# Residual moved into the expert tiles, with a token-contiguous output layout and a reworked final LayerNorm across the engines

A Trainium2 kernel in raw Bass, reviewed for correctness before it was run.

## The reference

~~~python
import numpy as np
import jax
import jax.numpy as jnp
def _softmax(x, axis=-1):
    return jax.nn.softmax(x, axis=axis)
def _gelu(x):
    return jax.nn.gelu(x, approximate=True)
def _silu(x):
    return jax.nn.silu(x)
def _sigmoid(x):
    return jax.nn.sigmoid(x)
def _layernorm(x, axis=-1, eps=1e-05):
    m = jnp.mean(x, axis=axis, keepdims=True)
    v = jnp.var(x, axis=axis, keepdims=True)
    return (x - m) / jnp.sqrt(v + eps)
def _scatter_add(tgt, idx, src, axis=0):
    return tgt.at[idx].add(src)
def _segment_sum(src, seg, n):
    return jax.ops.segment_sum(src, seg, n)
kernel_name = 'mk_seq_postln_d1_jaxref_r8_36a04b'
def setup_inputs(seed: int=0):
    np.random.seed(seed)
    _w = jnp.asarray
    def _L0_attn_setup():
        import jax, jax.numpy as jnp
        import numpy as np
        B, S, D_IN = (2, 256, 128)
        D_OUT, H, WINDOW = (128, 16, 64)
        HD = D_OUT // H
        key = jax.random.key(seed)
        k1, k2, k3, k4 = jax.random.split(key, 4)
        scale_in = 1.0 / np.sqrt(D_IN)
        scale_out = 1.0 / np.sqrt(D_OUT)
        return {'x': jax.random.normal(k1, (B, S, D_IN), dtype=jnp.float32), 'w_qkv': jax.random.normal(k2, (3 * D_OUT, D_IN), dtype=jnp.float32) * scale_in, 'w_out': jax.random.normal(k3, (D_OUT, D_OUT), dtype=jnp.float32) * scale_out, 'b_out': jax.random.normal(k4, (D_OUT,), dtype=jnp.float32) * scale_out}
    _L0_attn_in = _L0_attn_setup()
    def _L0_ffn_setup():
        import jax, jax.numpy as jnp
        import numpy as np
        B, S, H = (2, 128, 128)
        DFF = 256
        E = 8
        TOPK = 2
        def _expert_ffn(x, w1, b1, w2, b2, wg, bg, w3, b3):
            x1 = jnp.einsum('bsh,hf->bsf', x, w1) + b1
            x2 = jnp.einsum('bsh,hf->bsf', x, w2) + b2
            z = x1 * x2
            s = jax.nn.silu(jnp.einsum('bsf,fg->bsg', z, wg) + bg)
            return jnp.einsum('bsg,gh->bsh', s, w3) + b3
        key = jax.random.key(seed)
        ks = jax.random.split(key, 12)
        sc = 0.02
        return {'x': jax.random.normal(ks[0], (B, S, H), jnp.float32), 'gate_w': jax.random.normal(ks[1], (H, E), jnp.float32) * sc, 'gate_b': jnp.zeros((E,), jnp.float32), 'w1': jax.random.normal(ks[2], (E, H, DFF), jnp.float32) * sc, 'b1': jnp.zeros((E, DFF), jnp.float32), 'w2': jax.random.normal(ks[3], (E, H, DFF), jnp.float32) * sc, 'b2': jnp.zeros((E, DFF), jnp.float32), 'wg': jax.random.normal(ks[4], (E, DFF, DFF), jnp.float32) * sc, 'bg': jnp.zeros((E, DFF), jnp.float32), 'w3': jax.random.normal(ks[5], (E, DFF, H), jnp.float32) * sc, 'b3': jnp.zeros((E, H), jnp.float32)}
    _L0_ffn_in = _L0_ffn_setup()
    _d = {'L0_attn_x': _L0_attn_in['x'], 'L0_attn_w_qkv': _L0_attn_in['w_qkv'], 'L0_attn_w_out': _L0_attn_in['w_out'], 'L0_attn_b_out': _L0_attn_in['b_out'], 'L0_ffn_gate_w': _L0_ffn_in['gate_w'], 'L0_ffn_gate_b': _L0_ffn_in['gate_b'], 'L0_ffn_w1': _L0_ffn_in['w1'], 'L0_ffn_b1': _L0_ffn_in['b1'], 'L0_ffn_w2': _L0_ffn_in['w2'], 'L0_ffn_b2': _L0_ffn_in['b2'], 'L0_ffn_wg': _L0_ffn_in['wg'], 'L0_ffn_bg': _L0_ffn_in['bg'], 'L0_ffn_w3': _L0_ffn_in['w3'], 'L0_ffn_b3': _L0_ffn_in['b3']}
    _x0 = _d['L0_attn_x']
    _d['L0_attn_x'] = jax.random.normal(jax.random.fold_in(jax.random.key(seed), 1), (4, 512, 128), dtype=_x0.dtype)
    del _x0
    return _d
def reference(L0_attn_x, L0_attn_w_qkv, L0_attn_w_out, L0_attn_b_out, L0_ffn_gate_w, L0_ffn_gate_b, L0_ffn_w1, L0_ffn_b1, L0_ffn_w2, L0_ffn_b2, L0_ffn_wg, L0_ffn_bg, L0_ffn_w3, L0_ffn_b3):
    def _L0_attn_ref(x, w_qkv, w_out, b_out):
        import jax, jax.numpy as jnp
        import numpy as np
        B, S, D_IN = (2, 256, 128)
        D_OUT, H, WINDOW = (128, 16, 64)
        HD = D_OUT // H
        b, s, _ = x.shape
        qkv = jnp.einsum('bsi,oi->bso', x, w_qkv)
        q, k, v = jnp.split(qkv, 3, axis=-1)
        def heads(t):
            return t.reshape(b, s, H, HD).transpose(0, 2, 1, 3)
        q, k, v = (heads(q), heads(k), heads(v))
        scores = jnp.einsum('bhqd,bhkd->bhqk', q, k) / jnp.sqrt(jnp.asarray(HD, x.dtype))
        i = jnp.arange(s)[:, None]
        j = jnp.arange(s)[None, :]
        allowed = (j <= i) & (i - j < WINDOW)
        scores = jnp.where(allowed[None, None], scores, jnp.asarray(-jnp.inf, x.dtype))
        attn = jax.nn.softmax(scores, axis=-1)
        ctx = jnp.einsum('bhqk,bhkd->bhqd', attn, v)
        ctx = ctx.transpose(0, 2, 1, 3).reshape(b, s, D_OUT)
        return jnp.einsum('bso,po->bsp', ctx, w_out) + b_out
    def _L0_ffn_ref(x, gate_w, gate_b, w1, b1, w2, b2, wg, bg, w3, b3):
        import jax, jax.numpy as jnp
        import numpy as np
        B, S, H = (2, 128, 128)
        DFF = 256
        E = 8
        TOPK = 2
        def _expert_ffn(x, w1, b1, w2, b2, wg, bg, w3, b3):
            x1 = jnp.einsum('bsh,hf->bsf', x, w1) + b1
            x2 = jnp.einsum('bsh,hf->bsf', x, w2) + b2
            z = x1 * x2
            s = jax.nn.silu(jnp.einsum('bsf,fg->bsg', z, wg) + bg)
            return jnp.einsum('bsg,gh->bsh', s, w3) + b3
        logits = jnp.einsum('bsh,he->bse', x, gate_w) + gate_b
        topv, topi = jax.lax.top_k(logits, TOPK)
        probs = jax.nn.softmax(topv, axis=-1)
        out = jnp.zeros_like(x)
        for e in range(E):
            we = jnp.sum(probs * (topi == e), axis=-1)
            y = _expert_ffn(x, w1[e], b1[e], w2[e], b2[e], wg[e], bg[e], w3[e], b3[e])
            out = out + we[..., None] * y
        return out
    x = L0_attn_x
    x = _layernorm(x + _L0_attn_ref(x, L0_attn_w_qkv, L0_attn_w_out, L0_attn_b_out), axis=-1)
    x = _layernorm(x + _L0_ffn_ref(x, L0_ffn_gate_w, L0_ffn_gate_b, L0_ffn_w1, L0_ffn_b1, L0_ffn_w2, L0_ffn_b2, L0_ffn_wg, L0_ffn_bg, L0_ffn_w3, L0_ffn_b3), axis=-1)
    return x
_drawn_inputs = setup_inputs
def setup_inputs(seed=0):
    import zlib
    import numpy as np
    out = dict(_drawn_inputs(seed))
    spreads = {'L0_ffn_gate_b': (0.0, 0.1),
     'L0_ffn_b1': (0.0, 0.8),
     'L0_ffn_b2': (0.0, 0.8),
     'L0_ffn_bg': (0.0, 0.7),
     'L0_ffn_b3': (0.0, 0.8)}
    factors = {'L0_ffn_w1': 8.0, 'L0_ffn_w2': 8.0, 'L0_ffn_wg': 8.0, 'L0_ffn_w3': 4.668}
    for name, (base, spread) in spreads.items():
        noise = np.random.default_rng([zlib.crc32(name.encode()), seed]).standard_normal(out[name].shape)
        drawn = base * np.exp(spread * noise) if base else spread * noise
        out[name] = jnp.asarray(drawn.astype(out[name].dtype))
    for name, factor in factors.items():
        out[name] = (out[name] * factor).astype(out[name].dtype)
    return out
~~~

## The kernel before

This version passed the check below.

Parts that the change does not touch are left out, as marked.

~~~python
from contextlib import ExitStack
import concourse.bass as bass
from concourse import mybir
F32 = mybir.dt.float32
F32R = mybir.dt.float32r
BF16 = mybir.dt.bfloat16
I32 = mybir.dt.int32
U32 = mybir.dt.uint32
ALU = mybir.AluOpType
ACT = mybir.ActivationFunctionType
AX_X = mybir.AxisListType.X
P = 128
HEADS = 16
HD = 8
WINDOW = 64
QT = 64
UNIT = 256
HALO = WINDOW
KEYS = UNIT + HALO
WIN = UNIT // QT
MASKED = -1.0e30
EPS = 1e-5
ROW = P + 2
# ... lines 24 to 29 left out
def rounds(t, per):
    g, c = t
    return g * per + (c // 4 + 1) * per
def tile_count(n, per, add):
    g, c = n
    return g * (8 * per) + (c * per + add)
def tile_rounds(n, per):
    g, c = n
    return g * per + (c // 8 + 1) * per
# ... lines 39 to 49 left out
def moe_layer_program(nc, x, w_qkv, w_out, b_out, gate_w, gate_b, w1, b1, w2, b2, wg, bg, w3, b3, out):
    B, S, D = x.shape
    E, _, F = w1.shape
    TOKENS = B * S
    STEPS = TOKENS // P
    PER_BATCH = S // P
    UNITS = TOKENS // UNIT
    SCALE = float(HD) ** -0.5
    assert D == P and HEADS * HD == D and PER_BATCH == 4 and E == 8 == STEPS - 8 and F == 2 * P
    ASSIGNED = 2 * TOKENS
    TILES = ASSIGNED // P + E - 1
    REGION = TOKENS + P
    SPARE = E * REGION
    EARLY = STEPS - 4
    PADS = REGION - EARLY * P
    NOWHERE = 1 << 20
    x_rows = x.rearrange("b s d -> (b s) d")
    out_rows = out.rearrange("b s d -> (b s) d")
    q_scratch = nc.dram_tensor("q_scratch", (2, 2, P, UNIT), F32, kind="Internal").ap()
    k_scratch = nc.dram_tensor("k_scratch", (2, 2, P, KEYS), F32, kind="Internal").ap()
    routed = nc.dram_tensor("routed", (SPARE + P, ROW), F32, kind="Internal").ap()
    expert_out = nc.dram_tensor("expert_out", (ASSIGNED, D), F32, kind="Internal").ap()
    with ExitStack() as ctx:
        def sb(name, shape, dt=F32):
            return ctx.enter_context(nc.sbuf_tensor(name, shape, dt))
        def sem(name):
            return ctx.enter_context(nc.semaphore(name))
        bank = [ctx.enter_context(nc.psum_tensor(f"bank{i}", [P, 512], F32)) for i in range(8)]
        s_bank = bank[0:2]
        t_bank = bank[2:4]
        o_bank = bank[4]
        out_bank = bank[5]
# ... lines 82 to 119 left out
        probs = [[sb(f"probs{i}{a}", [P, HEADS * QT]) for a in range(2)] for i in range(2)]
        o_den = sb("o_den", [P, 2, 8])
        o_norm = sb("o_norm", [P, 2, 8, HD])
        oT = sb("oT", [QT, 2, 2, QT])
        res = sb("res", [P, P])
        stats = sb("stats", [P, 6])
        mean_var = sb("mean_var", [P, 2])
        inv_std = sb("inv_std", [P, 3])
        rows = [sb(f"rows{i}", [P, 2, ROW]) for i in range(4)]
        x1_all = sb("x1_all", [P, STEPS, P])
        x1T = sb("x1T", [P, P])
        logits = sb("logits", [P, E])
        best = sb("best", [P, 8])
        best_at = sb("best_at", [P, 8], U32)
        gap = sb("gap", [P, 4])
        chosen = sb("chosen", [P, 2, E])
        picked = sb("picked", [P, E], BF16)
        before = [sb(f"before{i}", [P, E], BF16) for i in range(2)]
        place_e = sb("place_e", [P, E])
# ... lines 139 to 209 left out
        actT_made = sem("actT_made")
        actT_ready = sem("actT_ready")
        down_made = sem("down_made")
        down_read = sem("down_read")
        y_ready = sem("y_ready")
        y_sent = [sem(f"y_sent{i}") for i in range(8)]
        all_sent = sem("all_sent")
        two_loaded = [sem(f"two_loaded{q}") for q in range(4)]
        end_chain = sem("end_chain")
        end_inv = sem("end_inv")
        end_sum = sem("end_sum")
        pool_sum = sem("pool_sum")
        out_ready = sem("out_ready")
        const_ready = sem("const_ready")
        zeros_ready = [sem(f"zeros_ready{i}") for i in range(2)]
        pool_const = sem("pool_const")
        dve_const = sem("dve_const")
        weights_T = sem("weights_T")
        weights_ready = sem("weights_ready")
        xb_ready = sem("xb_ready")
        x_loaded = [sem(f"x_loaded{i}") for i in range(2)]
# ... lines 231 to 254 left out
        o_ready = sem("o_ready")
        oT_made = sem("oT_made")
        oT_ready = sem("oT_ready")
        y_made = sem("y_made")
        res_chain = sem("res_chain")
        norm_chain = sem("norm_chain")
        x1_ready = sem("x1_ready")
        x1T_made = sem("x1T_made")
        x1T_ready = sem("x1T_ready")
        x1_kept = sem("x1_kept")
        logits_made = sem("logits_made")
        route_chain = sem("route_chain")
        gap_ready = sem("gap_ready")
        gap_exp = sem("gap_exp")
        weight_chain = sem("weight_chain")
        rank_made = sem("rank_made")
        place_chain = sem("place_chain")
        before_ready = sem("before_ready")
        scattered = [sem(f"scattered{i}") for i in range(4)]
        rows_free = [sem(f"rows_free{i}") for i in range(4)]
        done = sem("done")
        block = ctx.enter_context(nc.Block())
        FIRST, LAST = -3, STEPS + 2
# ... lines 278 to 289 left out
        def run_tiles(eng, slot):
# ... lines 291 to 294 left out
            with eng.Fori(0, loops) as g:
                for c in range(first, first + 8):
                    slot((g, c), None)
            for s in range(first + 8 * loops, TILES + 4):
                slot((0, s), s)
        def tile_value(eng, table, n, most):
            g, c = n
            at = table[0:1, c:c + 1] if isinstance(g, int) else table[0:1, bass.ds(g * 8 + c, 1)]
            return eng.value_load(at, min_val=0, max_val=most)
        def experts_at(engine, n, s):
            if not has(s, 0, TILES + 3):
                return {}
            g, c = n
            five = tile_expert[0:1, c:c + 5] if isinstance(g, int) else tile_expert[0:1, bass.ds(g * 8 + c, 5)]
            _, values = nc.values_load_multi_w_load_instructions(
                five[:, 0:5:2], engines=[engine], min_val=0, max_val=E - 1,
                skip_runtime_bounds_check_because="the table counts experts and is cut at the last")
            return {d: v for d, v in zip((4, 2, 0), values) if has(s, d, TILES - 1 + d)}
        def of_expert(w, e):
            part = w[:, bass.ds(e, 1)]
            return part.rearrange("p o a n -> p (o a n)") if len(part.shape) == 4 else part.rearrange("p o n -> p (o n)")
        def unit_at(t, d):
            g, c = t
            assert (c + d) % 2 == 0
            return g, (c + d) // 2
        def ucount(u, per, add):
            g, c = u
            return g * (2 * per) + (c * per + add)
        def pcount(u, per):
            g, c = u
            return g * per + (c // 2 + 1) * per
        POOL_PARTS = 2
        def stack_queries(eng, i, part):
            hh, dup = part // 2, part % 2
            return eng.dma_start(
                q_stack[i][64 * dup + hh:64 * dup + hh + 61:4, :, hh, :].bitcast(F32),
                q_scratch[i].rearrange("w (d h g) n -> h (w d) g n", d=HD, h=4)[hh])
        def store_keys(eng, i):
            return eng.dma_start(k_scratch[i].rearrange("w f n -> f w n"), k_parts[:, :, :].bitcast(F32))
        def stack_keys(eng, i, part):
            return eng.dma_start(k_stack[i][32 * part:32 * part + 32, :, :].bitcast(F32),
                                 k_scratch[i][part // 2].rearrange("(r g) n -> r g n", g=4))
        @block.sync
        def _(eng):
            wait_value = eng.alloc_register("wait_value")
            def load_unit(u):
                g, c = u
# ... lines 342 to 354 left out
            def slot(t, s):
# ... lines 356 to 395 left out
                if s is None:
                    e = t[0] * 4 + (t[1] - 4)
                    for c, w in enumerate((w1, w2)):
                        eng.dma_start(w_up[:, bass.ds(e, 1), c, :],
                                      w[bass.ds(e, 1)].rearrange("e h f -> h e f")).then_inc(experts_loaded, 16)
                    for held, w in ((w_gate, wg), (w_down, w3)):
                        eng.dma_start(held[:, bass.ds(e, 1), :, :].rearrange("p e c n -> p (e c) n"),
                                      w[bass.ds(e, 1)].rearrange("e (c p) n -> p (e c) n", p=P)).then_inc(experts_loaded, 16)
                if has(s, 4, STEPS + 2):
                    v = later(t, -4)
                    wait_apart(eng, wait_value, const_ready, scattered[v[1] % 4], rounds(v, 32))
                    eng.nop().then_inc(rows_free[v[1] % 4], 1)
                if s is not None and STEPS - 4 <= s < STEPS:
                    held, b = ((b_up[:, :, 0, :], b1), (b_up[:, :, 1, :], b2), (b_gate[:, :, :], bg),
                               (b_down[:, :, :], b3))[s - STEPS + 4]
                    eng.dma_start(held, b.unsqueeze(0).broadcast_to([P, *b.shape])).then_inc(experts_loaded, 16)
            run_slots(eng, slot)
            eng.wait_ge(table_chain, 13)
            eng.wait_ge(padded, 16 * E)
            eng.wait_ge(spare_written, 16)
            eng.wait_ge(x1_kept, STEPS)
            for i in range(4):
                eng.wait_ge(scattered[i], 32 * STEPS // 4)
            def load_tile(n):
                i = n[1] % 8
                at = tile_value(eng, tile_row, n, SPARE)
                wait(eng, y_sent[i], tile_rounds(later(n, -8), 16))
                eng.dma_start(tile_x[i][:, :], routed[bass.ds(at, P), :]).then_inc(tile_loaded[i], 16)
            def tile_slot(n, s):
                if s == -1:
                    for c in range(2):
                        load_tile((0, c))
                if has(s, -1, TILES - 4):
                    load_tile(later(n, 3))
            run_tiles(eng, tile_slot)
            eng.wait_ge(all_sent, 1)
            for q in range(4):
                eng.dma_start(y_two[:, 4 * q:4 * q + 4, :, :],
                              expert_out[1024 * q:1024 * q + 1024, :].rearrange("(t p k) d -> p t k d", p=P, k=2)).then_inc(two_loaded[q], 16)
            for q in range(4):
                if q < 3:
                    eng.wait_ge(out_ready, 4 * (q + 1))
                else:
                    eng.wait_ge(last_ready, 4)
                eng.dma_start(out_rows[512 * q:512 * q + 512, :].rearrange("(t p) d -> p t d", p=P),
                              out_all[:, 4 * q:4 * q + 4, :]).then_inc(done, 16)
            eng.wait_ge(done, 64)
        @block.gpsimd
        def _(eng):
            wait_value = eng.alloc_register("wait_value")
            n = [0]
            def step(ins):
                n[0] += 1
                ins.then_inc(pool_const, 1)
                eng.wait_ge(pool_const, n[0])
# ... lines 451 to 493 left out
            def key_slots(u):
# ... lines 495 to 497 left out
                eng.tensor_tensor(k_slots[i][:, 4:8, :],
                                  k_parts[:, 0, :].bitcast(F32).unsqueeze(1).to_broadcast([P, 4, KEYS]),
                                  slot_col[:, 4:8].unsqueeze(2).to_broadcast([P, 4, KEYS]),
                                  ALU.mult).then_inc(slots_high, 1)
            def normalise(t):
                i = t[1] % 4
                wait_apart(eng, wait_value, const_ready, res_chain, count(t, 3, 3))
                eng.tensor_scalar(inv_std[:, 0:1], mean_var[:, 1:2], EPS, None, ALU.add).then_inc(norm_chain, 1)
                wait_apart(eng, wait_value, const_ready, x1_ready, count(t, 2, 0))
                eng.tensor_scalar(inv_std[:, 1:2], mean_var[:, 0:1], -1.0, None, ALU.mult).then_inc(norm_chain, 1)
                wait(eng, rows_free[i], rounds(t, 1))
                eng.wait_ge(norm_chain, count(t, 3, 2))
                eng.tensor_tensor(inv_std[:, 2:3], inv_std[:, 0:1], minus_half[:, :], ALU.pow).then_inc(norm_chain, 1)
                wait_apart(eng, wait_value, const_ready, norm_chain, count(t, 3, 3))
                eng.tensor_scalar(rows[i][:, :, 0:P], res[:, :].unsqueeze(1).to_broadcast([P, 2, P]),
                                  inv_std[:, 1:2], inv_std[:, 2:3], ALU.add, ALU.mult).then_inc(x1_ready, 1)
                g, c = t
                dest = dest_i[:, c, :] if isinstance(g, int) else dest_i[:, bass.ds(g * 4 + c, 1), :].rearrange("p o k -> p (o k)")
                eng.tensor_copy(rows[i][:, :, P:P + 1].bitcast(I32).rearrange("p k o -> p (k o)"), dest).then_inc(x1_ready, 1)
            def gap_of_two(t):
                wait(eng, route_chain, count(t, 5, 3))
                wait(eng, weight_chain, count(t, 3, 0))
                eng.tensor_tensor(gap[:, 0:1], best[:, 1:2], best[:, 0:1], ALU.subtract).then_inc(gap_ready, 1)
            def weights_of_two(t):
                i = t[1] % 4
                wait_apart(eng, wait_value, const_ready, gap_exp, count(t, 1, 1))
                eng.tensor_scalar(gap[:, 2:3], gap[:, 1:2], 1.0, None, ALU.add).then_inc(weight_chain, 1)
                eng.wait_ge(weight_chain, count(t, 3, 1))
                eng.tensor_tensor(rows[i][:, 0, P + 1:ROW], gap[:, 2:3], minus_one[:, :], ALU.pow).then_inc(weight_chain, 1)
                eng.wait_ge(weight_chain, count(t, 3, 2))
                eng.tensor_tensor(rows[i][:, 1, P + 1:ROW], gap[:, 1:2], rows[i][:, 0, P + 1:ROW],
                                  ALU.mult).then_inc(weight_chain, 1)
            def scatter(t, picks=(0, 1)):
                i = t[1] % 4
# ... lines 532 to 536 left out
                for k in picks:
                    eng.indirect_dma_start(
                        routed, bass.IndirectOffsetOnAxis(ap=place[i][:, k:k + 1], axis=0),
                        rows[i][:, k, :], None, bounds_check=SPARE + P - 1, oob_is_err=False).then_inc(scattered[i], 16)
            def slot(t, s):
                if has(s, 4, STEPS):
# ... lines 543 to 569 left out
                    scatter(later(t, -4), (1,))
            run_slots(eng, slot)
            scatter((0, STEPS - 1))
            def send(n):
                i = n[1] % 8
                wait_apart(eng, wait_value, const_ready, y_ready, tile_count(n, 1, 1))
                eng.indirect_dma_start(
                    expert_out, bass.IndirectOffsetOnAxis(ap=tile_x[i][:, P:P + 1].bitcast(I32), axis=0),
                    y[i][:, :], None, bounds_check=ASSIGNED - 1, oob_is_err=False).then_inc(y_sent[i], 16)
            def tile_slot(n, s):
                if has(s, 4, TILES + 3):
                    send(later(n, -4))
            run_tiles(eng, tile_slot)
            for i in range(8):
                eng.wait_ge(y_sent[i], 16 * ((TILES - 1 - i) // 8 + 1))
            eng.nop().then_inc(all_sent, 1)
            for q in range(3):
                eng.wait_ge(end_chain, 8 * (q + 1))
                t = slice(4 * q, 4 * q + 4)
                eng.tensor_scalar(inv_all[:, 0, t], mean_all[:, t, 1], EPS, None, ALU.add).then_inc(end_inv, 1)
                eng.tensor_scalar(inv_all[:, 1, t], mean_all[:, t, 0], -1.0, None, ALU.mult).then_inc(end_inv, 1)
                eng.wait_ge(end_inv, 4 * q + 2)
                eng.tensor_tensor(inv_all[:, 2, t], inv_all[:, 0, t], half_4[:, :], ALU.pow).then_inc(end_inv, 1)
                eng.wait_ge(end_inv, 4 * q + 3)
                eng.tensor_tensor(inv_all[:, 3, t], inv_all[:, 1, t], inv_all[:, 2, t], ALU.mult).then_inc(end_inv, 1)
                if q == 0:
                    eng.wait_ge(two_loaded[3], 16)
                    eng.tensor_tensor(total_all[:, 12:16, :], y_two[:, 12:16, 0, :], y_two[:, 12:16, 1, :],
                                      ALU.add).then_inc(pool_sum, 1)
            eng.wait_ge(end_chain, 33)
            t = slice(12, 16)
            eng.tensor_tensor(inv_all[:, 2, t], inv_all[:, 0, t], half_4[:, :], ALU.pow).then_inc(end_inv, 1)
        @block.scalar
        def _(eng):
            eng.wait_ge(weights_T, 1)
            for c in range(2):
                eng.copy(wT[:, c, :].rearrange("p (d h g) -> p g h d", d=HD, h=4),
                         unit_bank[:, P * c:P * c + P].rearrange("p (g h d) -> p g h d", g=4, h=4)).then_inc(weights_ready, 1)
            eng.copy(wT[:, 2, :], unit_bank[:, 2 * P:3 * P]).then_inc(weights_ready, 1)
            eng.copy(woT[:, :, :], out_bank[0:QT, 0:2 * P].rearrange("p (h n) -> p h n", h=2)).then_inc(weights_ready, 1)
            eng.wait_ge(halo_ready, 1)
            eng.wait_ge(dve_const, 3)
            def tokens_T(u):
# ... lines 613 to 616 left out
                wait(eng, xT_ready, ucount(u, 2, 0))
                eng.copy(xT[i][:, 0:HALO], xT[1 - i][:, UNIT:KEYS]).then_inc(xT_ready, 1)
                eng.copy(xT[i][:, HALO:KEYS], unit_bank[:, 0:UNIT]).then_inc(xT_ready, 1)
            def queries(u):
                i = u[1] % 2
# ... lines 622 to 632 left out
            def keys(u):
# ... lines 634 to 637 left out
                wait(eng, slots_low, ucount(u, 4, 0))
                eng.copy(k_parts[:, 0, :], unit_bank[:, 0:KEYS]).then_inc(k_hi, 1)
            def key_slots(u):
                i = u[1] % 2
                eng.wait_ge(k_hi, ucount(u, 1, 1))
                wait(eng, s_filled, ucount(u, 8, -8))
                for c in range(4):
                    eng.activation(k_slots[i][:, c, :], k_parts[:, 0, :].bitcast(F32), ACT.Copy,
                                   scale=slot_col[:, c:c + 1]).then_inc(slots_low, 1)
            def values(u):
                i = u[1] % 2
                wait(eng, v_made, ucount(u, 1, 1))
# ... lines 650 to 659 left out
            def slot(t, s):
# ... lines 661 to 669 left out
                if has(s, 3, STEPS + 2):
                    v = later(t, -3)
                    wait(eng, x1T_made, count(v, 1, 1))
                    wait(eng, logits_made, count(v, 1, 0))
                    eng.copy(x1T[:, :], route_bank[:, 0:P]).then_inc(x1T_ready, 1)
                if odd:
                    tokens_T(unit_at(t, 3))
# ... lines 677 to 682 left out
                    store_keys(eng, 0).then_inc(k_out, 16)
                if t[1] % 2 == 0 and has(s, -2, STEPS - 4):
                    key_slots(unit_at(t, 2))
                if s == -2:
                    eng.wait_ge(k_out, 16)
                    for part in range(4):
                        stack_keys(eng, 0, part).then_inc(stacked[0], 16)
                if t[1] % 2 == 0 and has(s, 0, STEPS - 2):
                    values(unit_at(t, 0))
                if has(s, 3, STEPS + 2):
                    v = later(t, -3)
                    g, c = v
                    dst = x1_all[:, c, :] if isinstance(g, int) else x1_all[:, bass.ds(g * 4 + c, 1), :].rearrange("p o d -> p (o d)")
                    eng.copy(dst, rows[c % 4][:, 0, 0:P]).then_inc(x1_kept, 1)
                if odd:
                    queries(unit_at(t, 3))
                if has(s, 3, STEPS + 2):
                    v = later(t, -3)
                    wait(eng, gap_ready, count(v, 1, 1))
                    eng.activation(gap[:, 1:2], gap[:, 0:1], ACT.Exp).then_inc(gap_exp, 1)
            run_slots(eng, slot)
            def tile_slot(n, s):
                if has(s, -1, TILES - 2):
                    m = later(n, 1)
                    wait(eng, tile_xT_made, tile_count(m, 1, 1))
                    wait(eng, up_made, tile_count(m, 1, -1))
                    eng.copy(tile_xT[m[1] % 2][:, :], xt_bank[:, 0:P]).then_inc(tile_xT_ready, 1)
                if has(s, 3, TILES + 2):
                    m = later(n, -3)
                    wait(eng, actT_made, tile_count(m, 1, 1))
                    wait(eng, down_made, tile_count(m, 1, -1))
                    eng.copy(actT[m[1] % 2][:, :, :], at_bank[:, 0:F].rearrange("p (c n) -> p c n", c=2)).then_inc(actT_ready, 1)
                if has(s, 1, TILES):
                    m = later(n, -1)
                    wait(eng, zT_made, tile_count(m, 1, 1))
                    wait(eng, gate_made, tile_count(m, 1, -1))
                    eng.copy(zT[m[1] % 2][:, :, :], zt_bank[:, 0:F].rearrange("p (c n) -> p c n", c=2)).then_inc(zT_ready, 1)
                if has(s, 2, TILES + 1):
                    m = later(n, -2)
                    wait(eng, gate_ready, tile_count(m, 1, 1))
                    wait(eng, actT_made, tile_count(m, 1, -1))
                    eng.activation(act[m[1] % 2][:, :], gate_in[m[1] % 2][:, :], ACT.Silu).then_inc(act_ready, 1)
            run_tiles(eng, tile_slot)
            for q in range(3):
                eng.wait_ge(end_inv, 4 * (q + 1))
                for t in range(4 * q, 4 * q + 4):
                    eng.activation(out_all[:, t, :], total_all[:, t, :], ACT.Identity, bias=inv_all[:, 3, t:t + 1],
                                   scale=inv_all[:, 2, t:t + 1]).then_inc(out_ready, 1)
        @block.vector
        def _(eng):
            wait_value = eng.alloc_register("wait_value")
            eng.memset(xT[1][:, :], 0.0).then_inc(halo_ready, 1)
            eng.wait_ge(ident_ready, 1)
            eng.tensor_reduce(head_of[:, :], ident[:, :].rearrange("p (d f) -> p f d", d=HD), AX_X,
                              ALU.add).then_inc(dve_const, 1)
            eng.wait_ge(dve_const, 1)
            eng.tensor_reduce(half_col[:, :], head_of[:, :].rearrange("p (h s l) -> p s h l", h=4, s=2),
                              mybir.AxisListType.XY, ALU.add).then_inc(dve_const, 1)
            eng.tensor_reduce(slot_col[:, :].rearrange("p (l h) -> p l h", l=2),
                              head_of[:, :].rearrange("p (h s l) -> p l h s", h=4, s=2), AX_X,
# ... lines 743 to 765 left out
            def spread_top(t, a, half):
# ... lines 767 to 770 left out
                eng.tensor_tensor(shift[a][half][r, :, :], top[a][r, :].unsqueeze(2).to_broadcast([64, 8, QT]),
                                  delta[r, :].unsqueeze(1).to_broadcast([64, 8, QT]),
                                  ALU.mult).then_inc(shift_ready, 1)
            def values_of(t):
                return values_bank(t)[:, 0:288].rearrange("p (a h n) -> p a h n", a=2, h=8)
# ... lines 776 to 781 left out
            def divide(t, half):
# ... lines 783 to 785 left out
                eng.tensor_tensor(o_norm[r, :, :, :], values_of(t)[r, :, :, c:c + HD],
                                  o_den[r, :, :].unsqueeze(3).to_broadcast([64, 2, 8, HD]),
                                  ALU.mult).then_inc(o_ready, 1)
            def residual(t):
                g, c = t
# ... lines 791 to 842 left out
            def places_of_chosen(t):
                eng.wait_ge(place_chain, count(t, 4, 1))
                eng.tensor_tensor(place_2[:, :, :], chosen[:, :, :], place_e[:, :].unsqueeze(1).to_broadcast([P, 2, E]),
                                  ALU.mult).then_inc(place_chain, 1)
            def sum_places(t):
                eng.wait_ge(place_chain, count(t, 4, 2))
# ... lines 849 to 913 left out
            def link(ins):
                links[0] += 1
                ins.then_inc(table_chain, 1)
                eng.wait_ge(table_chain, links[0])
            eng.wait_ge(totals_made, 2)
            link(eng.tensor_copy(total[:, :], route_bank[0:1, P:P + E]))
# ... lines 920 to 924 left out
            link(eng.tensor_tensor(passed[:, :, :], ends[:, :].unsqueeze(1).to_broadcast([1, TILES, E]),
                                   tile_at[:, :].unsqueeze(2).to_broadcast([1, TILES, E]), ALU.is_le))
            link(eng.tensor_reduce(table_f[:, 0, :], passed[:, :, :], AX_X, ALU.add))
            link(eng.tensor_scalar(jump[:, :], need[:, :], -float(P), float(REGION), ALU.mult, ALU.add))
            link(eng.tensor_tensor(jumps[:, :, :], passed[:, :, :], jump[:, :].unsqueeze(1).to_broadcast([1, TILES, E]), ALU.mult))
            link(eng.tensor_reduce(table_f[:, 1, :], jumps[:, :, :], AX_X, ALU.add))
            link(eng.tensor_tensor(table_f[:, 1, :], table_f[:, 1, :], tile_row0[:, :], ALU.add))
            link(eng.tensor_scalar(tile_expert[:, 4:4 + TILES], table_f[:, 0, :], float(E - 1), None, ALU.min))
            link(eng.tensor_scalar(tile_row[:, :], table_f[:, 1, :], float(SPARE), None, ALU.min))
            eng.wait_ge(experts_loaded, 16 * (4 * E + 4))
            def tile_slot(n, s):
                e = experts_at(mybir.EngineType.DVE, n, s)
                if 4 in e:
                    m = later(n, -4)
                    wait(eng, down_made, tile_count(m, 1, 1))
                    wait(eng, y_ready, tile_count(m, 1, 0))
                    eng.tensor_tensor(y_in[:, :], down_bank[:, 0:P], of_expert(b_down, e[4]), ALU.add).then_inc(down_read, 1)
                if 2 in e:
                    m = later(n, -2)
                    wait(eng, gate_made, tile_count(m, 1, 1))
                    wait(eng, act_ready, tile_count(m, 1, -1))
                    eng.tensor_tensor(gate_in[m[1] % 2][:, :], gate_bank[:, 0:F], of_expert(b_gate, e[2]),
                                      ALU.add).then_inc(gate_ready, 1)
                if 4 in e:
                    m = later(n, -4)
                    eng.wait_ge(down_read, tile_count(m, 1, 1))
                    eng.tensor_scalar(y[m[1] % 8][:, :], y_in[:, :], tile_x[m[1] % 8][:, P + 1:ROW], None,
                                      ALU.mult).then_inc(y_ready, 1)
                if 0 in e:
                    wait(eng, up_made, tile_count(n, 1, 1))
                    wait(eng, z_ready, tile_count(n, 1, 0))
                    eng.tensor_tensor(up[:, :, :].rearrange("p a n -> p (a n)"), up_bank[:, :], of_expert(b_up, e[0]),
                                      ALU.add).then_inc(up_ready, 1)
                    eng.wait_ge(up_ready, tile_count(n, 1, 1))
                    wait(eng, zT_made, tile_count(n, 1, -1))
                    eng.tensor_tensor(z[n[1] % 2][:, :], up[:, 0, :], up[:, 1, :], ALU.mult).then_inc(z_ready, 1)
            run_tiles(eng, tile_slot)
            eng.wait_ge(x1_kept, STEPS)
            for q in range(4):
                t = slice(4 * q, 4 * q + 4)
                if q < 3:
                    eng.wait_ge(two_loaded[q], 16)
                    eng.tensor_tensor(total_all[:, t, :], y_two[:, t, 0, :], y_two[:, t, 1, :], ALU.add).then_inc(end_sum, 1)
                    eng.wait_ge(end_sum, 2 * q + 1)
                else:
                    eng.wait_ge(pool_sum, 1)
                eng.tensor_tensor(total_all[:, t, :], total_all[:, t, :], x1_all[:, t, :], ALU.add).then_inc(end_sum, 1)
                eng.wait_ge(end_sum, 2 * q + 2 if q < 3 else 7)
                for j in range(4 * q, 4 * q + 4):
                    eng.bn_stats(stats_all[:, j, :], total_all[:, j, :]).then_inc(end_chain, 1)
                eng.wait_ge(end_chain, 8 * q + 4)
                for j in range(4 * q, 4 * q + 4):
                    eng.bn_aggr(mean_all[:, j, :], stats_all[:, j, :]).then_inc(end_chain, 1)
            t = slice(12, 16)
            eng.wait_ge(end_chain, 32)
            eng.tensor_scalar(inv_all[:, 0, t], mean_all[:, t, 1], EPS, None, ALU.add).then_inc(end_chain, 1)
            eng.wait_ge(end_inv, 3 * 4 + 1)
            for j in range(12, 16):
                eng.tensor_scalar(out_all[:, j, :], total_all[:, j, :], mean_all[:, j, 0:1], inv_all[:, 2, j:j + 1],
                                  ALU.subtract, ALU.mult).then_inc(last_ready, 1)
        @block.tensor
        def _(eng):
            wait_value = eng.alloc_register("wait_value")
            eng.wait_ge(weights_loaded, 32)
            eng.wait_ge(ident_ready, 1)
            eng.wait_ge(dve_const, 4)
            for c in range(3):
# ... lines 992 to 1011 left out
            def keys(u):
# ... lines 1013 to 1015 left out
                eng.matmul(unit_bank[:, 0:KEYS], wT[:, 1, :], xT[i][:, :]).then_inc(k_made, 1)
            def values(u, last):
                i = u[1] % 2
                wait(eng, k_hi, ucount(u, 1, 1 if last else 2))
                wait(eng, k_lo, ucount(u, 1, 1 if last else 2))
                for w in range(WIN):
                    ins = eng.matmul(unit_bank[:, P * w:P * w + P], xT[i][:, QT * w:QT * w + P], wT[:, 2, :])
# ... lines 1023 to 1091 left out
            def x1_T(t):
# ... lines 1093 to 1096 left out
                wait(eng, place_chain, count(t, 4, -3))
                eng.transpose(route_bank[:, 0:P], rows[t[1] % 4][:, 0, 0:P], ident[:, :]).then_inc(x1T_made, 1)
            def gate_logits(t):
                if is_step(t, 0):
# ... lines 1101 to 1153 left out
            eng.matmul(route_bank[:, P:P + E], ones_b[:, :], before[STEPS % 2][:, :]).then_inc(totals_made, 1)
            eng.wait_ge(table_chain, 13)
            for _ in range(11):
                eng.matmul(out_bank[:, :], ident_b[:, :], mask_q[:, 0:1, :].to_broadcast([P, 4, P]))
            eng.wait_ge(experts_loaded, 16 * (4 * E + 4))
            def tile_slot(n, s):
                e = experts_at(mybir.EngineType.PE, n, s)
                if 4 in e:
                    m = later(n, -4)
                    wait(eng, actT_ready, tile_count(m, 1, 1))
                    wait(eng, down_read, tile_count(m, 1, 0))
                    for c in range(2):
                        ins = eng.matmul(down_bank[:, 0:P], actT[m[1] % 2][:, c, :],
# ... lines 1167 to 1169 left out
                if 2 in e:
                    m = later(n, -2)
                    wait(eng, zT_ready, tile_count(m, 1, 1))
                    wait(eng, gate_ready, tile_count(m, 1, 0))
                    for c in range(2):
                        ins = eng.matmul(gate_bank[:, 0:F], zT[m[1] % 2][:, c, :],
# ... lines 1176 to 1178 left out
                if has(s, -1, TILES - 2):
                    m = later(n, 1)
                    wait(eng, tile_loaded[m[1] % 8], tile_rounds(m, 16))
                    wait(eng, tile_xT_ready, tile_count(m, 1, 0))
                    eng.transpose(xt_bank[:, 0:P], tile_x[m[1] % 8][:, 0:P], ident[:, :]).then_inc(tile_xT_made, 1)
                if has(s, 3, TILES + 2):
                    m = later(n, -3)
                    wait(eng, act_ready, tile_count(m, 1, 1))
                    wait(eng, actT_ready, tile_count(m, 1, 0))
                    for c in range(2):
                        ins = eng.transpose(at_bank[:, P * c:P * c + P], act[m[1] % 2][:, P * c:P * c + P], ident[:, :])
                    ins.then_inc(actT_made, 1)
                if has(s, 1, TILES):
                    m = later(n, -1)
                    wait(eng, z_ready, tile_count(m, 1, 1))
                    wait(eng, zT_ready, tile_count(m, 1, 0))
                    for c in range(2):
                        ins = eng.transpose(zt_bank[:, P * c:P * c + P], z[m[1] % 2][:, P * c:P * c + P], ident[:, :])
                    ins.then_inc(zT_made, 1)
                if 0 in e:
                    wait(eng, tile_xT_ready, tile_count(n, 1, 1))
                    wait(eng, up_ready, tile_count(n, 1, 0))
                    eng.matmul(up_bank[:, :], tile_xT[n[1] % 2][:, :], of_expert(w_up, e[0])).then_inc(up_made, 1)
            run_tiles(eng, tile_slot)
_INS = ["L0_attn_x", "L0_attn_w_qkv", "L0_attn_w_out", "L0_attn_b_out", "L0_ffn_gate_w", "L0_ffn_gate_b",
        "L0_ffn_w1", "L0_ffn_b1", "L0_ffn_w2", "L0_ffn_b2", "L0_ffn_wg", "L0_ffn_bg", "L0_ffn_w3", "L0_ffn_b3"]
_OUTS = [((4, 512, 128), "float32")]
def kernel(**inputs):
# ... lines 1207 to 1212 left out
    for name in _INS:
        a = _np.ascontiguousarray(inputs[name])
        arrays[f"in_{name}_dram"] = a
        args.append(nc.dram_tensor(f"in_{name}_dram", a.shape, _mybir.dt.from_np(a.dtype), kind="ExternalInput").ap())
    for i, (shape, dtype) in enumerate(_OUTS):
        dt = _mybir.dt.from_np(_np.dtype(dtype))
        args.append(nc.dram_tensor(f"out_{i}_dram", shape, dt, kind="ExternalOutput").ap())
# ... lines 1220 to 1223 left out
~~~

## The change

The two router weights of a token sum to one, so the residual can travel with the routed rows: each expert tile adds x1 plus the expert's bias before it is weighted. This removes the stored copy of x1 and one full-width addition at the end. The final loads and stores give each partition 16 consecutive tokens, so each DMA moves long contiguous runs, and the loads are shared by the SP and Activation queues. In the final LayerNorm, GpSimd keeps only the power, the Vector engine makes the bias, and the Scalar and Vector engines share the last four token columns.

~~~diff
--- before.py
+++ after.py
@@ -63,13 +63,14 @@
     EARLY = STEPS - 4
     PADS = REGION - EARLY * P
     NOWHERE = 1 << 20
     x_rows = x.rearrange("b s d -> (b s) d")
-    out_rows = out.rearrange("b s d -> (b s) d")
+    out_tokens = out.rearrange("b s d -> (b s) d").rearrange("(p t) d -> p t d", p=P)
     q_scratch = nc.dram_tensor("q_scratch", (2, 2, P, UNIT), F32, kind="Internal").ap()
     k_scratch = nc.dram_tensor("k_scratch", (2, 2, P, KEYS), F32, kind="Internal").ap()
     routed = nc.dram_tensor("routed", (SPARE + P, ROW), F32, kind="Internal").ap()
     expert_out = nc.dram_tensor("expert_out", (ASSIGNED, D), F32, kind="Internal").ap()
+    two_tokens = expert_out.rearrange("(p t k) d -> p t k d", p=P, k=2)
     with ExitStack() as ctx:
         def sb(name, shape, dt=F32):
             return ctx.enter_context(nc.sbuf_tensor(name, shape, dt))
         def sem(name):
@@ -125,9 +126,9 @@
         stats = sb("stats", [P, 6])
         mean_var = sb("mean_var", [P, 2])
         inv_std = sb("inv_std", [P, 3])
         rows = [sb(f"rows{i}", [P, 2, ROW]) for i in range(4)]
-        x1_all = sb("x1_all", [P, STEPS, P])
+        base = [sb(f"base{i}", [P, P]) for i in range(2)]
         x1T = sb("x1T", [P, P])
         logits = sb("logits", [P, E])
         best = sb("best", [P, 8])
         best_at = sb("best_at", [P, 8], U32)
@@ -215,11 +216,12 @@
         y_sent = [sem(f"y_sent{i}") for i in range(8)]
         all_sent = sem("all_sent")
         two_loaded = [sem(f"two_loaded{q}") for q in range(4)]
         end_chain = sem("end_chain")
-        end_inv = sem("end_inv")
+        var_ready = sem("var_ready")
+        inv_ready = sem("inv_ready")
+        bias_ready = sem("bias_ready")
         end_sum = sem("end_sum")
-        pool_sum = sem("pool_sum")
         out_ready = sem("out_ready")
         const_ready = sem("const_ready")
         zeros_ready = [sem(f"zeros_ready{i}") for i in range(2)]
         pool_const = sem("pool_const")
@@ -260,9 +262,9 @@
         norm_chain = sem("norm_chain")
         x1_ready = sem("x1_ready")
         x1T_made = sem("x1T_made")
         x1T_ready = sem("x1T_ready")
-        x1_kept = sem("x1_kept")
+        base_ready = sem("base_ready")
         logits_made = sem("logits_made")
         route_chain = sem("route_chain")
         gap_ready = sem("gap_ready")
         gap_exp = sem("gap_exp")
@@ -300,17 +302,17 @@
         def tile_value(eng, table, n, most):
             g, c = n
             at = table[0:1, c:c + 1] if isinstance(g, int) else table[0:1, bass.ds(g * 8 + c, 1)]
             return eng.value_load(at, min_val=0, max_val=most)
-        def experts_at(engine, n, s):
+        def experts_at(engine, n, s, stages=(4, 2, 0)):
             if not has(s, 0, TILES + 3):
                 return {}
             g, c = n
             five = tile_expert[0:1, c:c + 5] if isinstance(g, int) else tile_expert[0:1, bass.ds(g * 8 + c, 5)]
             _, values = nc.values_load_multi_w_load_instructions(
-                five[:, 0:5:2], engines=[engine], min_val=0, max_val=E - 1,
+                five[:, 4 - stages[0]:5:2], engines=[engine], min_val=0, max_val=E - 1,
                 skip_runtime_bounds_check_because="the table counts experts and is cut at the last")
-            return {d: v for d, v in zip((4, 2, 0), values) if has(s, d, TILES - 1 + d)}
+            return {d: v for d, v in zip(stages, values) if has(s, d, TILES - 1 + d)}
         def of_expert(w, e):
             part = w[:, bass.ds(e, 1)]
             return part.rearrange("p o a n -> p (o a n)") if len(part.shape) == 4 else part.rearrange("p o n -> p (o n)")
         def unit_at(t, d):
@@ -328,8 +330,10 @@
             hh, dup = part // 2, part % 2
             return eng.dma_start(
                 q_stack[i][64 * dup + hh:64 * dup + hh + 61:4, :, hh, :].bitcast(F32),
                 q_scratch[i].rearrange("w (d h g) n -> h (w d) g n", d=HD, h=4)[hh])
+        def load_two(eng, q):
+            eng.dma_start(y_two[:, 4 * q:4 * q + 4, :, :], two_tokens[:, 4 * q:4 * q + 4, :, :]).then_inc(two_loaded[q], 16)
         def store_keys(eng, i):
             return eng.dma_start(k_scratch[i].rearrange("w f n -> f w n"), k_parts[:, :, :].bitcast(F32))
         def stack_keys(eng, i, part):
             return eng.dma_start(k_stack[i][32 * part:32 * part + 32, :, :].bitcast(F32),
@@ -412,9 +416,8 @@
             run_slots(eng, slot)
             eng.wait_ge(table_chain, 13)
             eng.wait_ge(padded, 16 * E)
             eng.wait_ge(spare_written, 16)
-            eng.wait_ge(x1_kept, STEPS)
             for i in range(4):
                 eng.wait_ge(scattered[i], 32 * STEPS // 4)
             def load_tile(n):
                 i = n[1] % 8
@@ -428,18 +431,15 @@
                 if has(s, -1, TILES - 4):
                     load_tile(later(n, 3))
             run_tiles(eng, tile_slot)
             eng.wait_ge(all_sent, 1)
+            for q in (0, 2):
+                load_two(eng, q)
             for q in range(4):
-                eng.dma_start(y_two[:, 4 * q:4 * q + 4, :, :],
-                              expert_out[1024 * q:1024 * q + 1024, :].rearrange("(t p k) d -> p t k d", p=P, k=2)).then_inc(two_loaded[q], 16)
-            for q in range(4):
-                if q < 3:
-                    eng.wait_ge(out_ready, 4 * (q + 1))
-                else:
-                    eng.wait_ge(last_ready, 4)
-                eng.dma_start(out_rows[512 * q:512 * q + 512, :].rearrange("(t p) d -> p t d", p=P),
-                              out_all[:, 4 * q:4 * q + 4, :]).then_inc(done, 16)
+                eng.wait_ge(out_ready, (4, 8, 12, 14)[q])
+                if q == 3:
+                    eng.wait_ge(last_ready, 2)
+                eng.dma_start(out_tokens[:, 4 * q:4 * q + 4, :], out_all[:, 4 * q:4 * q + 4, :]).then_inc(done, 16)
             eng.wait_ge(done, 64)
         @block.gpsimd
         def _(eng):
             wait_value = eng.alloc_register("wait_value")
@@ -575,31 +575,31 @@
                 wait_apart(eng, wait_value, const_ready, y_ready, tile_count(n, 1, 1))
                 eng.indirect_dma_start(
                     expert_out, bass.IndirectOffsetOnAxis(ap=tile_x[i][:, P:P + 1].bitcast(I32), axis=0),
                     y[i][:, :], None, bounds_check=ASSIGNED - 1, oob_is_err=False).then_inc(y_sent[i], 16)
+            def residual_base(n):
+                i = n[1] % 8
+                g, c = n
+                at = tile_expert[0:1, 4 + c:5 + c] if isinstance(g, int) else tile_expert[0:1, bass.ds(g * 8 + (4 + c), 1)]
+                e = eng.value_load(at, min_val=0, max_val=E - 1)
+                wait(eng, tile_loaded[i], tile_rounds(n, 16))
+                wait(eng, down_read, tile_count(n, 1, -1))
+                eng.tensor_tensor(base[c % 2][:, :], tile_x[i][:, 0:P], of_expert(b_down, e), ALU.add).then_inc(base_ready, 1)
             def tile_slot(n, s):
+                if has(s, 3, TILES + 2):
+                    residual_base(later(n, -3))
                 if has(s, 4, TILES + 3):
                     send(later(n, -4))
+            eng.wait_ge(table_chain, 13)
+            eng.wait_ge(experts_loaded, 16 * (4 * E + 4))
             run_tiles(eng, tile_slot)
             for i in range(8):
                 eng.wait_ge(y_sent[i], 16 * ((TILES - 1 - i) // 8 + 1))
             eng.nop().then_inc(all_sent, 1)
-            for q in range(3):
-                eng.wait_ge(end_chain, 8 * (q + 1))
+            for q in range(4):
                 t = slice(4 * q, 4 * q + 4)
-                eng.tensor_scalar(inv_all[:, 0, t], mean_all[:, t, 1], EPS, None, ALU.add).then_inc(end_inv, 1)
-                eng.tensor_scalar(inv_all[:, 1, t], mean_all[:, t, 0], -1.0, None, ALU.mult).then_inc(end_inv, 1)
-                eng.wait_ge(end_inv, 4 * q + 2)
-                eng.tensor_tensor(inv_all[:, 2, t], inv_all[:, 0, t], half_4[:, :], ALU.pow).then_inc(end_inv, 1)
-                eng.wait_ge(end_inv, 4 * q + 3)
-                eng.tensor_tensor(inv_all[:, 3, t], inv_all[:, 1, t], inv_all[:, 2, t], ALU.mult).then_inc(end_inv, 1)
-                if q == 0:
-                    eng.wait_ge(two_loaded[3], 16)
-                    eng.tensor_tensor(total_all[:, 12:16, :], y_two[:, 12:16, 0, :], y_two[:, 12:16, 1, :],
-                                      ALU.add).then_inc(pool_sum, 1)
-            eng.wait_ge(end_chain, 33)
-            t = slice(12, 16)
-            eng.tensor_tensor(inv_all[:, 2, t], inv_all[:, 0, t], half_4[:, :], ALU.pow).then_inc(end_inv, 1)
+                eng.wait_ge(var_ready, q + 1)
+                eng.tensor_tensor(inv_all[:, 2, t], inv_all[:, 0, t], half_4[:, :], ALU.pow).then_inc(inv_ready, 1)
         @block.scalar
         def _(eng):
             eng.wait_ge(weights_T, 1)
             for c in range(2):
@@ -688,13 +688,8 @@
                     for part in range(4):
                         stack_keys(eng, 0, part).then_inc(stacked[0], 16)
                 if t[1] % 2 == 0 and has(s, 0, STEPS - 2):
                     values(unit_at(t, 0))
-                if has(s, 3, STEPS + 2):
-                    v = later(t, -3)
-                    g, c = v
-                    dst = x1_all[:, c, :] if isinstance(g, int) else x1_all[:, bass.ds(g * 4 + c, 1), :].rearrange("p o d -> p (o d)")
-                    eng.copy(dst, rows[c % 4][:, 0, 0:P]).then_inc(x1_kept, 1)
                 if odd:
                     queries(unit_at(t, 3))
                 if has(s, 3, STEPS + 2):
                     v = later(t, -3)
@@ -722,11 +717,14 @@
                     wait(eng, gate_ready, tile_count(m, 1, 1))
                     wait(eng, actT_made, tile_count(m, 1, -1))
                     eng.activation(act[m[1] % 2][:, :], gate_in[m[1] % 2][:, :], ACT.Silu).then_inc(act_ready, 1)
             run_tiles(eng, tile_slot)
-            for q in range(3):
-                eng.wait_ge(end_inv, 4 * (q + 1))
-                for t in range(4 * q, 4 * q + 4):
+            eng.wait_ge(all_sent, 1)
+            for q in (1, 3):
+                load_two(eng, q)
+            for q in range(4):
+                eng.wait_ge(bias_ready, q + 1)
+                for t in range(4 * q, 4 * q + (4 if q < 3 else 2)):
                     eng.activation(out_all[:, t, :], total_all[:, t, :], ACT.Identity, bias=inv_all[:, 3, t:t + 1],
                                    scale=inv_all[:, 2, t:t + 1]).then_inc(out_ready, 1)
         @block.vector
         def _(eng):
@@ -932,21 +930,22 @@
             link(eng.tensor_scalar(tile_expert[:, 4:4 + TILES], table_f[:, 0, :], float(E - 1), None, ALU.min))
             link(eng.tensor_scalar(tile_row[:, :], table_f[:, 1, :], float(SPARE), None, ALU.min))
             eng.wait_ge(experts_loaded, 16 * (4 * E + 4))
             def tile_slot(n, s):
-                e = experts_at(mybir.EngineType.DVE, n, s)
-                if 4 in e:
+                e = experts_at(mybir.EngineType.DVE, n, s, (2, 0))
+                if has(s, 4, TILES + 3):
                     m = later(n, -4)
                     wait(eng, down_made, tile_count(m, 1, 1))
+                    wait(eng, base_ready, tile_count(m, 1, 1))
                     wait(eng, y_ready, tile_count(m, 1, 0))
-                    eng.tensor_tensor(y_in[:, :], down_bank[:, 0:P], of_expert(b_down, e[4]), ALU.add).then_inc(down_read, 1)
+                    eng.tensor_tensor(y_in[:, :], down_bank[:, 0:P], base[m[1] % 2][:, :], ALU.add).then_inc(down_read, 1)
                 if 2 in e:
                     m = later(n, -2)
                     wait(eng, gate_made, tile_count(m, 1, 1))
                     wait(eng, act_ready, tile_count(m, 1, -1))
                     eng.tensor_tensor(gate_in[m[1] % 2][:, :], gate_bank[:, 0:F], of_expert(b_gate, e[2]),
                                       ALU.add).then_inc(gate_ready, 1)
-                if 4 in e:
+                if has(s, 4, TILES + 3):
                     m = later(n, -4)
                     eng.wait_ge(down_read, tile_count(m, 1, 1))
                     eng.tensor_scalar(y[m[1] % 8][:, :], y_in[:, :], tile_x[m[1] % 8][:, P + 1:ROW], None,
                                       ALU.mult).then_inc(y_ready, 1)
@@ -958,29 +957,29 @@
                     eng.wait_ge(up_ready, tile_count(n, 1, 1))
                     wait(eng, zT_made, tile_count(n, 1, -1))
                     eng.tensor_tensor(z[n[1] % 2][:, :], up[:, 0, :], up[:, 1, :], ALU.mult).then_inc(z_ready, 1)
             run_tiles(eng, tile_slot)
-            eng.wait_ge(x1_kept, STEPS)
+            def shift_of_mean(q):
+                t = slice(4 * q, 4 * q + 4)
+                eng.wait_ge(inv_ready, q + 1)
+                eng.scalar_tensor_tensor(out=inv_all[:, 3, t], in0=mean_all[:, t, 0], scalar=-1.0, in1=inv_all[:, 2, t],
+                                         op0=ALU.mult, op1=ALU.mult).then_inc(bias_ready, 1)
             for q in range(4):
                 t = slice(4 * q, 4 * q + 4)
-                if q < 3:
-                    eng.wait_ge(two_loaded[q], 16)
-                    eng.tensor_tensor(total_all[:, t, :], y_two[:, t, 0, :], y_two[:, t, 1, :], ALU.add).then_inc(end_sum, 1)
-                    eng.wait_ge(end_sum, 2 * q + 1)
-                else:
-                    eng.wait_ge(pool_sum, 1)
-                eng.tensor_tensor(total_all[:, t, :], total_all[:, t, :], x1_all[:, t, :], ALU.add).then_inc(end_sum, 1)
-                eng.wait_ge(end_sum, 2 * q + 2 if q < 3 else 7)
+                eng.wait_ge(two_loaded[q], 16)
+                eng.tensor_tensor(total_all[:, t, :], y_two[:, t, 0, :], y_two[:, t, 1, :], ALU.add).then_inc(end_sum, 1)
+                eng.wait_ge(end_sum, q + 1)
                 for j in range(4 * q, 4 * q + 4):
                     eng.bn_stats(stats_all[:, j, :], total_all[:, j, :]).then_inc(end_chain, 1)
                 eng.wait_ge(end_chain, 8 * q + 4)
                 for j in range(4 * q, 4 * q + 4):
                     eng.bn_aggr(mean_all[:, j, :], stats_all[:, j, :]).then_inc(end_chain, 1)
-            t = slice(12, 16)
-            eng.wait_ge(end_chain, 32)
-            eng.tensor_scalar(inv_all[:, 0, t], mean_all[:, t, 1], EPS, None, ALU.add).then_inc(end_chain, 1)
-            eng.wait_ge(end_inv, 3 * 4 + 1)
-            for j in range(12, 16):
+                eng.wait_ge(end_chain, 8 * q + 8)
+                eng.tensor_scalar(inv_all[:, 0, t], mean_all[:, t, 1], EPS, None, ALU.add).then_inc(var_ready, 1)
+                if q:
+                    shift_of_mean(q - 1)
+            shift_of_mean(3)
+            for j in range(14, 16):
                 eng.tensor_scalar(out_all[:, j, :], total_all[:, j, :], mean_all[:, j, 0:1], inv_all[:, 2, j:j + 1],
                                   ALU.subtract, ALU.mult).then_inc(last_ready, 1)
         @block.tensor
         def _(eng):
~~~

## The check

The check is the build for the chip, then a run in the instruction-level simulator with its race detector on. The run must end, and the outputs must be finite and agree with the reference within bounds. The ways it can end:

A. it passes
B. a data race: two accesses to the same memory (SBUF, PSUM or DRAM) that nothing orders, a PSUM bank conflict among them
C. a semaphore race: a wait that different increments can meet, or an increment or clear that is not ordered with a wait and can change what the wait sees
D. deadlock or hang: instructions wait on each other for ever, whether the build finds the cycle, the simulator stops, or the run times out
E. NaN or inf turns up in an output or on the way
F. wrong values: finite, but they differ from the reference by more than the check allows
G. a read of memory that was never written or still holds another tile's data, or an access out of bounds
H. the build refuses the kernel: no space, an operand or instruction that the hardware rules do not allow, or a check of the builder such as low-precision accumulation
I. the chip stops the program with an error

## The review, before the run

**Algebra.** The weights are `(1+e)^-1` and `e·(1+e)^-1`, which sum to one. Hence w0(x1+y0)+w1(x1+y1) = x1+w0·y0+w1·y1. Both routed copies of a row carry x1 in columns 0:P, in fp32. The tile load writes all of `tile_x[i][:, :]`, pad rows included, and `residual_base` waits for `tile_loaded`, so `tile_x[i][:, 0:P]` adds no unwritten read.

**base[2], the place that deserves the least trust.** GpSimd writes it and the Vector engine reads it.
- RAW: the Vector engine waits `base_ready >= m+1` for tile m.
- WAR: GpSimd waits `down_read >= m-1`, which means tiles 0..m-2 have been read. Tile m-2 is the last user of `base[m%2]`.
- Parity holds, because a loop trip is 8 tiles and the tail uses absolute indices. For tiles 0 and 1 the value is at most 0, and `wait` already receives such values elsewhere.

**Progress.** GpSimd slot s runs `residual_base(s-3)`, then `send(s-4)`.
- `residual_base(m)` needs `down_read >= m-1`. The previous slot's `send(m-2)` already waited for `y_ready` of that tile, so it holds.
- Its `tile_loaded` needs the load of tile m, which waits for `y_sent` of tile m-8, issued several slots earlier.
- Vector slot s needs `base` of tile s-4, made in GpSimd slot s-1. No cycle exists.

**tile_x reuse.** The reload of tile m+8 waits for `y_sent` of tile m. That follows `y_ready`, then `down_read`, then `base_ready`, so the new GpSimd read is covered.

**Expert index.** `tile_expert` holds tile k at column 4+k. The old stage 4 read column c for tile c-4, and `residual_base` reads column 4+tile, which agrees. With stages `(2, 0)` the slice is `2:5:2`, columns 2 and 4, which are tiles c-2 and c. The default `(4, 2, 0)` still starts at 0. The guard `has(s, 4, TILES + 3)` covers the same 39 tiles as `4 in e`.

**Tables and biases on GpSimd.** It waits `table_chain` 13 and `experts_loaded` 16·36 before `run_tiles`, so `tile_expert` and `b_down` are complete. Neither producer waits for GpSimd's tile phase. Register loads and register-addressed operands have precedents on other engines, and GpSimd already uses a dynamic slice of `dest_i`.

**Removal of x1_kept.** It guarded the Scalar engine's copy out of `rows`, which is gone. The remaining PE read reaches `scattered` through x1T, logits, gap, weights and scatter. Both `rows_free` and the tile loads wait on `scattered`.

**Layout.** Row 2·token+k of `expert_out` is viewed as `(p t k)`, so token = 16p+t. `out_tokens` uses `(p t)`, the same token. Statistics are per token, so the permutation is harmless. Scattered destinations are unchanged.

**Final loads.** The SP queue issues q=0,2 and the Activation queue q=1,3, each after `all_sent`. GpSimd increments that only after every `y_sent` total. Each `two_loaded[q]` has one DMA of 16.

**Final counts.**
- `end_sum` reaches q+1.
- `end_chain` reaches 8q+4, then 8q+8.
- `var_ready`, `inv_ready` and `bias_ready` each reach q+1.
- `out_ready` gains 4, 4, 4, 2, matching `(4, 8, 12, 14)`. `last_ready` gains 2.
- `done` gains 64.

`shift_of_mean(q-1)` reads means the Vector engine has already waited for, and `inv_ready` orders the GpSimd power before it. Scalar reads `inv_all[:, 2]` and `[:, 3]` after `bias_ready`, which covers GpSimd transitively. Columns 14 and 15 follow `shift_of_mean(3)`.

**Space and build.** `x1_all` (8 KiB per partition) leaves and two 512-byte buffers arrive. Semaphores grow by one net. GpSimd touches no PSUM. The remaining doubt is hidden code: a leftover use of a removed name, or a register limit on GpSimd.

**Numerics.** Only the order of a few fp32 additions changes.

Chances: A 0.88, B 0.03, C 0.01, D 0.02, E 0.01, F 0.02, G 0.01, H 0.02, I 0.00.
Forecast: A

## The result

The version passed the check. It also gave the right result on a Trainium2 chip.

## Why

No earlier try and no run with a part left out is shown. The pass and the chip run confirm the whole; the reasons below are read from the code, and every slip named is not run.

**The two base buffers.** GpSimd writes `base[c % 2]` and the Vector engine reads `base[m[1] % 2]`.
- The read of tile m is held by `wait(eng, base_ready, tile_count(m, 1, 1))`, which is m+1 increments.
- The write for tile m is held by `wait(eng, down_read, tile_count(n, 1, -1))`, which is m-1 increments, so tiles 0 to m-2 have been read. Tile m-2 is the last user of that buffer.
- A loop trip is 8 tiles, so parity survives the trip boundary. With a single buffer, the same wait would let the write for tile m run beside the read of tile m-1.

**Progress between GpSimd and Vector.** In GpSimd's `tile_slot`, the offsets in `residual_base(later(n, -3))` and `send(later(n, -4))` put the base of a tile one slot before that tile is sent. The send waits on `y_ready`, which needs that base. If the base of a tile stood after the send of the same tile, GpSimd would block at the send while the Vector engine waited for a base that comes later in GpSimd's order.

**The residual's place in the sum.** The gap is turned into `(1+e)^-1` and `e·(1+e)^-1` by the two ops on `rows[i][:, 0, P + 1:ROW]` and `rows[i][:, 1, P + 1:ROW]`. They sum to one up to rounding, so adding x1 before the multiplication in both copies adds x1 once. With weights that did not sum to one, the residual would be scaled.

**The token layout.** The removed load reads `expert_out[1024 * q:1024 * q + 1024, :].rearrange("(t p k) d -> p t k d", p=P, k=2)`. Together with the removed store, which uses `"(t p) d -> p t d"` on `out_rows`, this shows that row 2·token+k holds the k-th part of a token.
- The new view `"(p t k) d -> p t k d"` puts token 16p+t at partition p, column t. `out_tokens` with `"(p t) d -> p t d"` puts the same token there.
- Changing one view alone would permute tokens. Keeping `x1_all`, which held token 128·step+p, would have added another token's residual in almost every row. The layout change therefore depends on the residual having moved.

**The expert index.** `tile_expert[:, 4:4 + TILES]` puts tile k at column 4+k. The slice `five[:, 4 - stages[0]:5:2]` with stages (2, 0) takes columns 2 and 4 of the five, which are tiles c-2 and c. Leaving the slice at 0:5:2 while `zip` ran over two stages would have given stage 2 the expert of tile c-4.

**The final counts.** Scalar makes 4, 4, 4 and 2 outputs, and SP waits `(4, 8, 12, 14)[q]`, with `last_ready` 2 for columns 14 and 15. A last wait of 16 would never be met. Before each group of outputs Scalar waits for `bias_ready`. That also covers the power in `inv_all[:, 2, t]`, because `shift_of_mean` waits `inv_ready` q+1 before it increments.

**The split loads.** Both queues wait `all_sent`, which GpSimd raises only after the full total of each `y_sent[i]`. Each `two_loaded[q]` has one DMA.

**Not settled.** The bodies of `has`, `wait` and `wait_apart` and the writers of the pad rows are among the lines left out. That the pad rows are finite follows only from the pass and from the earlier reads of the same columns. No times are given, so whether the change is faster is open.

## On a chip

A simulator pass leaves open the real interleaving of the loads issued from SP and Activation; the Trainium skill, page "DMA: Bandwidth & Descriptors", says that nothing orders DMAs across the engines except the full completion semaphore. The code meets that with the `y_sent` totals behind `all_sent` and one `two_loaded[q]` per load, and the result on the Trainium2 chip was right.

## The review in hindsight

The forecast was A, and it was right. The deciding step was the work on the two base buffers: "GpSimd waits `down_read >= m-1`, which means tiles 0..m-2 have been read. Tile m-2 is the last user of `base[m%2]`." The progress argument then closed the matching deadlock, by placing base, send and Vector read in slots s-1 and s.

The count of `out_ready` as 4, 4, 4, 2 against `(4, 8, 12, 14)` and the column arithmetic for stages `(2, 0)` closed two other easy places for a slip.

One step is thinner than the rest. "Row 2·token+k of `expert_out`" is stated without its source. The removed `"(t p k) d -> p t k d"` load and the removed `"(t p) d -> p t d"` store together show it. The review also did not say that the new layout would have clashed with the old `x1_all`, so that two parts of the change depend on each other. Its line "Only the order of a few fp32 additions changes" is not exact: x1 is now also multiplied by the two rounded weights, which adds roundings.

## What to carry to other kernels

When work moves to another engine through a small ring of buffers, write down for tile m which earlier tile last used the slot, and check that the wait value covers the read of that tile; then place producer, consumer and the next wait in code order to look for a cycle. When a DRAM view changes, derive the token from the old view and from the new one, and check every other tensor that meets the data in the same positions. When the last group of outputs is split between engines, recount each semaphore to its final value.
